# A change to a kernel

A Trainium2 kernel in raw Bass. Each change is traced through the code before it is run; then its result is given, and at the end why.

## The inputs

From the reference program:

~~~python
kernel_name = 'mk_decoder_preln_d2_seqx_r8_129f4d'
~~~

The reference program's inputs, by name, type and shape:

~~~text
x: float32 [8, 128, 256]
ctx_2048: float32 [8, 128, 256]
L0_attn_wq_sem: float32 [256, 1024]
L0_attn_wk_sem: float32 [256, 1024]
L0_attn_wq_geo: float32 [256, 1024]
L0_attn_wk_geo: float32 [256, 1024]
L0_attn_wv: float32 [256, 2048]
L0_attn_wo: float32 [2048, 256]
L0_attn_gate_logit: float32 [16]
L0_ffn_w1: float32 [1024, 256]
L0_ffn_w2: float32 [256, 1024]
L1_attn_Wq: float32 [2048, 256]
L1_attn_Wk: float32 [2048, 256]
L1_attn_Wv: float32 [2048, 256]
L1_attn_Wg: float32 [2048, 256]
L1_attn_Wo: float32 [256, 2048]
L1_attn_Ws1: float32 [16, 256]
L1_attn_Ws2: float32 [1024, 16]
L1_attn_bs2: float32 [1024]
L1_attn_g_norm_weight: float32 [128]
L1_ffn_wq_gate: int32 [704, 256]
L1_ffn_s_gate: float32 [704]
L1_ffn_wq_up: int32 [704, 256]
L1_ffn_s_up: float32 [704]
L1_ffn_wq_down: int32 [256, 704]
L1_ffn_s_down: float32 [256]
~~~

## The kernel

This version passes the check below. Parts that the changes do not touch are left out, as marked.

~~~python
import numpy as np
import concourse.bass as bass
from concourse import mybir
from contextlib import ExitStack
F32 = mybir.dt.float32
F32R = mybir.dt.float32r
BF16 = mybir.dt.bfloat16
I32 = mybir.dt.int32
ALU = mybir.AluOpType
ACT = mybir.ActivationFunctionType
AX = mybir.AxisListType
B, S, D = 8, 128, 256
KT = D // 128
N = B * S
HB = B // 2
HN = HB * S
H = 16
PAIRS = H // 2
EPS = 1e-5
MASKED = -1e9
MAGIC = 1.5 * 2.0 ** 23
CLAMP = 32.0
FF0 = 1024
# ... lines 24 to 29 stand in the diff
def hold(eng, sem, pair, per, off, k):
    value = after(pair, per, off, k)
    if isinstance(value, int) and value <= 0:
        return
    eng.wait_ge(sem, value)
# ... lines 35 to 46 left out
class Norm:
    def __init__(self, nc, ctx, sb, sem, x, banks, ident):
        self.x, self.banks, self.ident = x, banks, ident
# ... lines 50 to 65 left out
    def vector_stats(self, dve, r, half):
# ... lines 67 to 73 left out
        dve.tensor_scalar(self.var_eps[:, mine], self.mv[:, mine, 1], EPS, None, ALU.add).then_inc(self.var_ready, 1)
# ... lines 75 to 78 left out
    def vector_apply(self, dve, r, half):
        dve.wait_ge(self.rstd_ready, 2 * r + half + 1)
        for b in range(half * HB, (half + 1) * HB):
            dve.tensor_scalar(self.xn[:, b, :], self.x[:, b, :], self.mv[:, b, 0:1], self.rstd[:, b:b + 1],
                              ALU.subtract, ALU.mult).then_inc(self.xn_ready, 1)
# ... lines 84 to 91 left out
    def scalar(self, act, turns, half):
        for j in range(2 * half, 2 * half + 2):
            act.wait_ge(self.turned, turns * HB + j + 1)
            act.activation(self.hi[:, :, j * 256:(j + 1) * 256],
                           self.banks[4 + j][:, :].rearrange("p (k n) -> p k n", k=KT), ACT.Copy).then_inc(self.hi_ready, 1)
    def vector_low(self, dve, q, half):
        for j in range(2 * half, 2 * half + 2):
            dve.wait_ge(self.hi_ready, q * HB + j + 1)
            dve.tensor_tensor(self.lo[:, :, j * 256:(j + 1) * 256],
                              self.banks[4 + j][:, :].rearrange("p (k n) -> p k n", k=KT),
                              self.hi[:, :, j * 256:(j + 1) * 256].bitcast(F32), ALU.subtract).then_inc(self.lo_ready, 1)
def split_product(pe, out, w_hi, w_lo, x_hi, x_lo):
    passes = [(w, x) for kt in range(KT) for w, x in ((w_hi(kt), x_hi(kt)), (w_hi(kt), x_lo(kt)), (w_lo(kt), x_hi(kt)))]
    for i, (w, x) in enumerate(passes):
        last = pe.matmul(out, w, x, start=(i == 0), stop=(i == len(passes) - 1))
    return last
def decoder(nc, a, out):
    outer = ExitStack()
    with outer:
        def tensors(stack, prefix=""):
            def sb(name, shape, dt=F32):
                return stack.enter_context(nc.sbuf_tensor(prefix + name, shape, dt))
            return sb
        def sem(name):
            return outer.enter_context(nc.semaphore(name))
        sb = tensors(outer)
        banks = [outer.enter_context(nc.psum_tensor(f"bank{i}", [128, 512], F32)) for i in range(8)]
        x = sb("x", [128, B, D])
        ctx = sb("ctx", [128, B, D])
        ctxT = sb("ctxT", [128, KT, N])
        ident = sb("ident", [128, 128])
# ... lines 123 to 128 stand in the diff
        const_in = sem("const_in")
        x_in = sem("x_in")
        ctx_in = sem("ctx_in")
        const_ready = sem("const_ready")
        def masks(dve):
# ... lines 134 to 139 stand in the diff
        kept = {}
        def slot_weights(stack):
# ... lines 142 to 156 stand in the diff
        slot_hi_done = sem("a1_w_hi")
        slot_lo_done = sem("a1_w_lo")
# ... lines 159 to 162 left out
        def swiglu_weights(stack):
            sb = tensors(stack, "f1_")
            for n in ("gate", "up"):
                kept.update({f"{n}_int": sb(f"{n}_int", [128, KT, HID], I32), f"{n}_hi": sb(f"{n}_hi", [128, KT, HID], F32R),
# ... lines 167 to 177 left out
        sb = tensors(early, "x0_")
# ... lines 179 to 185 left out
        def semantic_attention(st):
            sb = tensors(st, "a0_")
            QK0, OUT, QK1, V = range(4)
            w_raw = sb("w_raw", [128, 2048])
            w_hi = sb("w_hi", [128, 2048], F32R)
            w_lo = sb("w_lo", [128, 2048], F32R)
# ... lines 192 to 211 left out
            PROJ, SC, PT, OO = banks[0:4], banks[4:6], banks[6], banks[7]
# ... lines 213 to 225 left out
            cleared = sem("a0_cleared")
# ... lines 227 to 240 left out
            with nc.Block() as block:
# ... lines 242 to 304 left out
                def _(act):
# ... lines 306 to 318 left out
                    def step(p, c, proj, attn, tail, more):
# ... lines 320 to 324 left out
                        def exps(e):
                            hold(act, maxed, p, 2, c - 1, e)
                            hold(act, turned, p, 2, c - 2, e)
                            for b in range(HB):
                                last = act.activation(probs[e][:, b, :], SC[e][:, b * 128:(b + 1) * 128], ACT.Exp,
                                                      bias=nmax[e][:, b:b + 1], accum_out=rsum[e][:, b:b + 1])
# ... lines 331 to 469 left out
                def _(pe):
                    pe.wait_ge(const_in, 6 * 16)
                    norm.tensor(pe, 0, 0)
                    def step(p, c, proj, attn, tail, more):
                        h = 1 - c
                        def project_qk(k):
# ... lines 476 to 486 left out
                            cols = slice(c * HN, (c + 1) * HN)
# ... lines 488 to 490 left out
                        def project_v(j):
# ... lines 492 to 494 left out
                            for b in range(2):
                                t0 = (c * HB + 2 * j + b) * S
# ... lines 497 to 500 left out
                        def scores(e):
                            hold(pe, rotated, p, 4, c - 1, 3)
                            for b in range(HB):
                                cols = slice(b * S, (b + 1) * S)
# ... lines 505 to 522 left out
                        def project_out(j):
# ... lines 524 to 530 left out
                            for b in range(2):
                                t0 = (2 * j + b) * S
# ... lines 533 to 576 left out
        def sigmoid_cross(st):
# ... lines 578 to 582 left out
            SC, OO = banks[4:6], banks[6:8]
# ... lines 584 to 591 left out
            with nc.Block() as block:
# ... lines 593 to 606 left out
                def _(dve):
# ... lines 608 to 613 left out
                    def ternary(i):
# ... lines 615 to 620 left out
                        dve.tensor_scalar(w_round[:, :], w_round[:, :], MAGIC, 1.0, ALU.subtract, ALU.min).then_inc(rounding, 1)
                        dve.wait_ge(rounding, 3 * i + 2)
                        dve.tensor_scalar(w_ternary[:, i, :], w_round[:, :], -1.0, None, ALU.max).then_inc(rounding, 1)
                    for j in range(B // 2):
                        dve.wait_ge(mixed, j + 1)
                        xs = x[:, 2 * j:2 * j + 2, :]
                        dve.tensor_tensor(xs, xs, OO[j % 2][:, :].rearrange("p (b n) -> p b n", b=2), ALU.add).then_inc(added, 1)
# ... lines 628 to 665 left out
        def ternary_ffn(st):
            sb = tensors(st, "f0_")
            row = lambda n: sb(n, [128, B])
            amax, clipped, inv, scale1, back1 = (row(n) for n in ("amax", "clipped", "inv", "scale1", "back1"))
# ... lines 670 to 690 left out
            chain = sem("f0_quantize_chain")
            h_turned = sem("f0_h_turned")
# ... lines 693 to 719 stand in the diff
                                           ALU.subtract).then_inc(slot_lo_done, 1)
                @block.scalar
                def _(act):
                    def copy_rows(j):
                        act.wait_ge(x_turned, j + 1)
                        act.activation(xqT[:, :, j * 512:(j + 1) * 512],
                                       XT[j][:, :].bitcast(BF16).rearrange("p (k n) -> p k n", k=KT), ACT.Copy).then_inc(x_evac, 1)
                    copy_rows(0)
                    def step(p, c, begin, quantize, finish, more):
# ... lines 729 to 738 left out
                        if quantize:
                            hold(act, h_turned, p, 1, c - 1, 0)
# ... lines 741 to 748 stand in the diff
                @block.vector
                def _(dve):
                    dve.tensor_scalar(mean127[:, :], w_mean[:, :], 1.0 / 127.0, None, ALU.mult).then_inc(prep, 1)
                    def quantize_rows(half):
                        mine, done = slice(half * HB, (half + 1) * HB), 1 + 5 * half
                        dve.wait_ge(norm.xn_ready, 2 * B + (half + 1) * HB)
                        dve.tensor_reduce(amax[:, mine], norm.xn[:, mine, :], AX.X, ALU.max, apply_absolute_value=True).then_inc(prep, 1)
                        dve.wait_ge(prep, done + 1)
                        dve.tensor_scalar(clipped[:, mine], amax[:, mine], EPS, None, ALU.max).then_inc(prep, 1)
                        dve.wait_ge(prep, done + 2)
                        dve.reciprocal(inv[:, mine], clipped[:, mine]).then_inc(prep, 1)
                        dve.tensor_scalar(back1[:, mine], clipped[:, mine], mean127[:, 0:1], None, ALU.mult).then_inc(prep, 1)
# ... lines 761 to 763 left out
                        for b in range(half * HB, (half + 1) * HB):
                            dve.tensor_scalar(x_round[:, b, :], norm.xn[:, b, :], scale1[:, b:b + 1], MAGIC,
                                              ALU.mult, ALU.add).then_inc(xrounded, 1)
                        for b in range(half * HB, (half + 1) * HB):
                            dve.wait_ge(xrounded, b + 1)
                            dve.tensor_scalar(xq[:, b, :], x_round[:, b, :], MAGIC, None, ALU.subtract).then_inc(xq_ready, 1)
                    quantize_rows(0)
                    def step(p, c, begin, quantize, finish, more):
                        if begin:
                            hold(dve, gelu_done, p, 1, c - 2, 0)
                            dve.tensor_copy(back_now[c][:, :], back1[:, bass.ds(p * 2 + c, 1)]).then_inc(back_set, 1)
# ... lines 775 to 778 left out
                        if quantize:
                            o = 1 - c
                            hold(dve, gelu_done, p, 1, c - 1, 0)
                            dve.tensor_reduce(h_amax[o][:, :], hidden[o][:, :], AX.X, ALU.max, apply_absolute_value=True).then_inc(chain, 1)
# ... lines 783 to 790 left out
                            dve.tensor_scalar(hidden[o][:, :], hidden[o][:, :], h_scale[o][:, :], MAGIC, ALU.mult, ALU.add).then_inc(chain, 1)
                            hold(dve, chain, p, 6, c - 1, 4)
                            hold(dve, h_turned, p, 1, c - 2, 0)
                            dve.tensor_scalar(hq[o][:, :], hidden[o][:, :], MAGIC, None, ALU.subtract).then_inc(chain, 1)
# ... lines 795 to 798 left out
                        if finish:
                            hold(dve, down, p, 1, c - 2, 0)
                            xs = x[:, bass.ds(p * 2 + (c - 2), 1), :].rearrange("p o n -> p (o n)")
                            dve.scalar_tensor_tensor(out=xs, in0=YY[c][:, 0:D], scalar=h_back[c][:, :], in1=xs,
                                                     op0=ALU.mult, op1=ALU.add).then_inc(added, 1)
# ... lines 804 to 840 left out
        def slot_attention(st):
            sb = tensors(st, "a1_")
# ... lines 843 to 849 stand in the diff
            gate = [sb(f"gate{c}", [128, HB, 256]) for c in range(2)]
# ... lines 851 to 856 stand in the diff
            qz = sb("qz", [128, 2 * HB, M])
            okmax = sb("okmax", [128, 2 * HB])
            qsum = sb("qsum", [128, 2 * HB])
            qinv = sb("qinv", [128, HB, 2])
            qzT = sb("qzT", [128, HN])
            w2T = [sb(f"w2T{e}", [128, HN]) for e in range(2)]
# ... lines 863 to 867 left out
            ogT = [sb(f"ogT{e}", [128, HN]) for e in range(2)]
            ogT_hi = [sb(f"ogT_hi{e}", [128, HN], F32R) for e in range(2)]
            ogT_lo = [sb(f"ogT_lo{e}", [128, HN], F32R) for e in range(2)]
# ... lines 871 to 873 left out
            PROJ, AUX, AA, MIX, OO = banks[0:3], banks[3], banks[4:6], banks[6], banks[7]
            RANK = [banks[3], banks[6]]
# ... lines 876 to 881 stand in the diff
            vg_evac = sem("a1_vg_evac")
            gated = sem("a1_gated")
# ... lines 884 to 894 stand in the diff
            ok_chain = sem("a1_ok_chain")
            ok_exp = sem("a1_ok_exp")
# ... lines 897 to 922 left out
            with nc.Block() as block:
                @block.sync
                def _(sp):
                    with sp.Fori(1, PAIRS) as p:
                        sp.wait_ge(lo_done, p * 4)
                        sp.dma_start(w_raw[:, :], a["w1"][bass.ds(p, 1)].rearrange("o p n -> (o p) n")).then_inc(w_in, 16)
                    sp.wait_ge(lo_done, PAIRS * 4)
                    sp.dma_start(w_raw[:, 2048:2560], a["w1"][PAIRS][:, 2048:2560]).then_inc(w_in, 16)
                @block.gpsimd
                def _(pool):
                    norm.pool(pool, 3, 1)
                    def step(p, c, proj, attn, tail, more):
                        h = 1 - c
                        def split_low(i, ahead=0, count=None):
                            pool.wait_ge(hi_done, (p + ahead) * 4 + (i if count is None else count) + 1)
                            pool.tensor_tensor(part(w_lo, i), part(w_raw, i), part(w_hi, i).bitcast(F32), ALU.subtract).then_inc(lo_done, 1)
                        def output_low(e):
                            hold(pool, out_hi, p, 2, c - 2, e)
                            pool.tensor_tensor(ogT_lo[e][:, :], ogT[e][:, :], ogT_hi[e][:, :].bitcast(F32), ALU.subtract).then_inc(out_lo, 1)
# ... lines 942 to 964 left out
                        if proj:
# ... lines 966 to 973 left out
                            if c == 1:
                                if more:
                                    split_low(S_QK1, 1)
                                split_low(S_OUT, 1, count=None if more else 0)
# ... lines 978 to 983 left out
                def _(act):
                    norm.scalar(act, 1, 0)
# ... lines 986 to 993 stand in the diff
                        def split_high(i, ahead=0):
                            act.wait_ge(w_in, (p + ahead) * 16 + 16)
                            hold(act, projected, p, 8, 2 * ahead - 1, (1, 3, 4, 7)[i])
                            act.activation(part(w_hi, i), part(w_raw, i), ACT.Copy).then_inc(hi_done, 1)
                        def swap_halves(k):
# ... lines 999 to 1001 left out
                            act.activation(sw[0:64, :], bank[64:128, :], ACT.Copy)
                            act.activation(sw[64:128, :], bank[0:64, :], ACT.Copy).then_inc(halves_swapped, 1)
                        def copy_vg(b):
                            hold(act, projected, p, 8, c, 4 + b)
                            hold(act, o_full, p, 2, c - 2, 1)
                            hold(act, gated, p, 4, c, b - 2)
                            act.activation(v[c][:, b, :], PROJ[(4 + b) % 3][:, 0:256], ACT.Copy)
# ... lines 1009 to 1019 stand in the diff
                        def copy_qzT():
                            hold(act, qz_turned, p, 1, c - 1, 0)
                            hold(act, a_full, p, 4, c - 2, 3)
                            act.activation(qzT[:, :], MIX[:, :], ACT.Copy).then_inc(qz_evac, 1)
                        def copy_out(e):
                            hold(act, o_full, p, 2, c - 1, e)
                            hold(act, out_turned, p, 2, c - 2, e)
                            act.activation(og[e][:, :, :], by_batch(OO[:, :]), ACT.Copy).then_inc(o_copied, 1)
# ... lines 1028 to 1034 left out
                        def copy_ogT(e):
                            hold(act, out_turned, p, 2, c - 2, e)
                            act.activation(ogT[e][:, :], MIX[:, :], ACT.Copy, scale=gain_half[:, :]).then_inc(out_evac, 1)
                        def output_high(e):
                            hold(act, out_evac, p, 2, c - 2, e)
                            act.activation(ogT_hi[e][:, :], ogT[e][:, :], ACT.Copy).then_inc(out_hi, 1)
# ... lines 1041 to 1046 stand in the diff
                            exp_ok()
                        if tail:
                            output_high(0)
# ... lines 1050 to 1055 left out
                        if proj:
                            if c == 0 and not is_first(p, c):
                                split_high(S_VG)
                            if c == 1 and more:
                                split_high(S_QK0, 1)
                            if is_first(p, c):
                                norm.scalar(act, 1, 1)
# ... lines 1063 to 1069 stand in the diff
                        if attn:
                            copy_out(0)
# ... lines 1072 to 1081 left out
                @block.vector
                def _(dve):
# ... lines 1084 to 1089 stand in the diff
                            hold(dve, halves_swapped, p, 4, c, k)
                            hold(dve, a_full, p, 4, c - 2, k // 2)
                            dve.tensor_tensor(by_batch(qk[c][k // 2][k % 2][:, :]), by_batch(PROJ[k % 3][:, :]),
                                              rope1[:, 0:1, :].to_broadcast([128, HB, S]), ALU.mult).then_inc(qk_read, 1)
                        def add_sine(k):
# ... lines 1095 to 1097 left out
                            dve.tensor_tensor(dst[:, :], dst[:, :], swapped[k][:, :], ALU.add).then_inc(rotated, 1)
                        def causal(k):
                            hold(dve, a_full, p, 4, c - 1, k)
                            if k < 2:
                                hold(dve, ok_full, p, 1, c - 2, 0)
# ... lines 1103 to 1106 left out
                            keep = mask_t[:, :].unsqueeze(1).to_broadcast([128, HB, 128])
                            if k < 2:
                                dve.scalar_tensor_tensor(out=dst, in0=src, scalar=128.0 ** -0.5, in1=keep,
                                                         op0=ALU.mult, op1=ALU.mult).then_inc(a_evac, 1)
                            else:
# ... lines 1112 to 1122 stand in the diff
                            hold(dve, ok_full, p, 1, c - 1, 0)
                            hold(dve, qz_ready, p, 1, c - 2, 0)
                            dve.tensor_tensor(ok[:, :, :], groups(MIX[:, :]), enz[h][:, :, :, :].rearrange("p b e m -> p (b e) m"),
                                              ALU.mult).then_inc(ok_chain, 1)
                            hold(dve, ok_chain, p, 3, c - 1, 0)
                            dve.tensor_reduce(okmax[:, :], ok[:, :, :], AX.X, ALU.max).then_inc(ok_chain, 1)
                            hold(dve, ok_chain, p, 3, c - 1, 1)
                            dve.tensor_tensor(ok[:, :, :], ok[:, :, :], okmax[:, :].unsqueeze(2).to_broadcast([128, 2 * HB, M]),
                                              ALU.subtract).then_inc(ok_chain, 1)
                        def sum_slots():
                            hold(dve, ok_exp, p, 1, c - 1, 0)
                            dve.tensor_reduce(qsum[:, :], ok[:, :, :], AX.X, ALU.add).then_inc(q_inv, 1)
# ... lines 1135 to 1138 left out
                        def silu(b):
                            hold(dve, vg_evac, p, 4, c, b)
                            hold(dve, og_ready, p, 2, c - 2, 1)
                            dve.scalar_tensor_tensor(out=gate[c][:, b, :], in0=tanh[b % 2][:, :], scalar=1.0,
                                                     in1=PROJ[(4 + b) % 3][:, 256:512], op0=ALU.add, op1=ALU.mult).then_inc(gated, 1)
                        def mean():
                            hold(dve, squared, p, 2, c - 1, 1)
                            hold(dve, rms_done, p, 1, c - 2, 0)
                            dve.tensor_scalar(mean_eps[:, :, :], ssum[:, :, :], 1.0 / 128, EPS, ALU.mult, ALU.add).then_inc(mean_done, 1)
                        def residual(j):
                            hold(dve, summed, p, 2, c - 2, j)
                            xs = x[:, HB * c + 2 * j:HB * c + 2 * j + 2, :]
                            dve.tensor_tensor(xs, xs, OO[:, :].rearrange("p (b n) -> p b n", b=2), ALU.add).then_inc(added, 1)
# ... lines 1152 to 1158 left out
                        if proj:
                            clip()
# ... lines 1161 to 1170 stand in the diff
                        if attn:
                            causal(2)
# ... lines 1173 to 1202 left out
                def _(pe):
                    norm.tensor(pe, 3, 0)
                    def slot_rank(c):
                        pe.wait_ge(norm.lo_ready, HB + 2 * c + 2)
# ... lines 1207 to 1213 stand in the diff
                        h = 1 - c
                        def project_qk(k):
# ... lines 1216 to 1226 left out
                            cols = slice(c * HN, (c + 1) * HN)
                            split_product(pe, PROJ[k % 3][:, :],
                                          lambda kt: w4(w_hi)[:, kt, e, is_k, :], lambda kt: w4(w_lo)[:, kt, e, is_k, :],
                                          lambda kt: norm.hi[:, kt, cols], lambda kt: norm.lo[:, kt, cols]).then_inc(projected, 1)
                        def project_vg(b):
# ... lines 1232 to 1237 left out
                            t0 = (c * HB + b) * S
                            split_product(pe, PROJ[(4 + b) % 3][:, :],
# ... lines 1240 to 1262 stand in the diff
                            for b in range(HB):
                                cols = slice(b * S, (b + 1) * S)
                                last = pe.matmul(AA[e][:, cols], qk[h][e][1][:, cols], qk[h][e][0][:, cols], start=True, stop=True)
                            last.then_inc(a_full, 1)
                        def into_slots():
                            hold(pe, a_evac, p, 4, c - 1, 1)
                            hold(pe, qz_evac, p, 1, c - 2, 0)
                            hold(pe, enz_ready, p, 1, c - 1, 0)
# ... lines 1271 to 1274 left out
                            last.then_inc(ok_full, 1)
# ... lines 1276 to 1281 left out
                        def out_of_slots(e):
# ... lines 1283 to 1286 left out
                            for b in range(HB):
                                cols = slice(b * S, (b + 1) * S)
                                last = pe.matmul(AA[e][:, cols], esT[h][rows, cols], qzT[rows, cols], start=True, stop=True)
                            last.then_inc(a_full, 1)
# ... lines 1291 to 1312 left out
                        def project_out(j):
# ... lines 1314 to 1320 left out
                            for b in range(2):
                                t0 = (2 * j + b) * S
                                passes = [(o, w, e) for e in range(2) for o, w in ((ogT_hi, w_hi), (ogT_hi, w_lo), (ogT_lo, w_hi))]
                                for i, (o, w, e) in enumerate(passes):
                                    last = pe.matmul(OO[:, b * 256:(b + 1) * 256], o[e][:, t0:t0 + S], wo(w)[:, e, :],
# ... lines 1326 to 1331 left out
                            slot_scores()
                            project_qk(0)
# ... lines 1334 to 1340 stand in the diff
                            project_qk(1)
                        if is_first(p, c):
                            norm.tensor(pe, 3, 1)
                        if tail:
                            turn_out(1)
                        if proj:
# ... lines 1347 to 1352 stand in the diff
                            project_qk(3)
                        if attn:
                            out_of_slots(0)
                        if tail:
# ... lines 1357 to 1364 stand in the diff
                            project_vg(0)
                        if attn:
# ... lines 1367 to 1375 left out
        def causal_cross(st):
            sb = tensors(st, "x1_")
            HD = D // H
            GH = 4
            GROUPS = H // GH
# ... lines 1381 to 1390 left out
            QT, SC, PT, OO = banks[4:8], banks[0:4], banks[4:6], banks[6:8]
# ... lines 1392 to 1423 left out
            with nc.Block() as block:
                @block.sync
                def _(sp):
                    sp.dma_start(head_rows[:, :], a["head_rows"]).then_inc(rows_in, 16)
                    sp.dma_start(kept["gate_int"][:, :, :], a["ffn1_gate"]).then_inc(ffn1_in, 16)
                    sp.dma_start(kept["up_int"][:, :, :], a["ffn1_up"]).then_inc(ffn1_in, 16)
                    full = 128 * (len(HC) - 1)
                    d_int = kept["d_int"]
                    for n in ("gate", "up"):
                        sp.dma_start(kept[f"s_{n}"][:, 0:len(HC) - 1], a[f"s_{n}_full"]).then_inc(ffn1_down_in, 16)
                        sp.dma_start(kept[f"s_{n}"][0:HC[-1], len(HC) - 1:len(HC)], a[f"s_{n}_last"]).then_inc(ffn1_down_in, 16)
                    sp.dma_start(d_int[:, 0:len(HC) - 1, :], a["ffn1_down"][0:full, :].rearrange("(m p) n -> p m n", p=128)).then_inc(ffn1_down_in, 16)
                    sp.dma_start(d_int[0:HC[-1], len(HC) - 1, :], a["ffn1_down"][full:HID, :]).then_inc(ffn1_down_in, 16)
                    sp.dma_start(kept["d_scale"][:, :], a["s_down"].unsqueeze(0).to_broadcast([128, D])).then_inc(ffn1_down_in, 16)
# ... lines 1438 to 1532 left out
                def _(pe):
# ... lines 1534 to 1537 left out
                    def step(p, c, begin):
                        def scores(g):
                            kt, at = g // 2, (g % 2) * GH
# ... lines 1541 to 1571 left out
        def swiglu(st):
            sb = tensors(st, "f1_")
            names = ("gate", "up")
            w_hi, w_lo, s_in = ({n: kept[k.format(n)] for n in names} for k in ("{}_hi", "{}_lo", "s_{}"))
# ... lines 1576 to 1578 left out
            PROJ, YY = banks[0:4], banks[4:8]
# ... lines 1580 to 1585 left out
            with nc.Block() as block:
# ... lines 1587 to 1626 left out
                def _(pe):
                    norm.tensor(pe, 5, 0)
                    pe.wait_ge(ffn1_lo_done, 2)
                    for u, (c, m) in enumerate(units):
                        r, cols = HC[m], slice(c * HN, (c + 1) * HN)
# ... lines 1632 to 1637 left out
                        for i, n in enumerate(names):
                            split_product(pe, PROJ[2 * (u % 2) + i][0:r, :],
                                          lambda kt: w_hi[n][:, kt, m * 128:m * 128 + r], lambda kt: w_lo[n][:, kt, m * 128:m * 128 + r],
                                          lambda kt: norm.hi[:, kt, cols], lambda kt: norm.lo[:, kt, cols]).then_inc(projected, 1)
                        if m == len(HC) - 1:
                            pe.wait_ge(gated, (c + 1) * len(HC))
                            pe.wait_ge(ffn1_down_ready, 2)
                            for j in range(2 * c, 2 * c + 2):
                                for b in range(2):
                                    t0 = (2 * (j % 2) + b) * S
# ... lines 1648 to 1651 left out
        def store(st):
            stored = sem("stored")
            with nc.Block() as block:
                @block.sync
                def _(sp):
                    sp.dma_start(out.rearrange("b t d -> t b d"), x[:, :, :]).then_inc(stored, 16)
                    sp.wait_ge(stored, 16)
# ... lines 1659 to 1671 left out
def tables():
    f = np.float32
    ident = np.eye(128, dtype=f)
    row, col = np.arange(128)[:, None], np.arange(128)[None, :]
    mask = np.where(col <= row, 0, MASKED).astype(f)
    mask_t = (row <= col).astype(f)
# ... lines 1678 to 1682 left out
    one, zero = np.ones((64, S), f), np.zeros((64, S), f)
# ... lines 1684 to 1689 left out
def layout(i):
    def heads(w, n):
        return w.reshape(KT, 128, PAIRS, 2, n)
    q = np.concatenate([heads(i["L0_attn_wq_sem"], 64), heads(i["L0_attn_wq_geo"], 64)], -1)
    k = np.concatenate([heads(i["L0_attn_wk_sem"], 64), heads(i["L0_attn_wk_geo"], 64)], -1)
    qk = np.stack([q, k], 4).transpose(2, 1, 0, 3, 4, 5).reshape(PAIRS, 128, 1024)
    def with_output_rows(*parts):
        *first, wo = parts
        wo = wo.reshape(PAIRS, 2, 128, D).transpose(0, 2, 1, 3).reshape(PAIRS, 128, 2 * D)
        first = np.concatenate(first, -1)
        return np.concatenate([np.concatenate([first, first[:1]]), np.concatenate([wo[:1], wo])], -1)
    v = i["L0_attn_wv"].reshape(KT, 128, PAIRS, 256).transpose(2, 1, 0, 3).reshape(PAIRS, 128, 512)
    qk1 = np.stack([i[n].T.reshape(KT, 128, PAIRS, 2, 128) for n in ("L1_attn_Wq", "L1_attn_Wk")], 4)
# ... lines 1703 to 1708 stand in the diff
        scales[f"s_{n}_full"] = i[f"L1_ffn_s_{n}"][:full].reshape(-1, 128).T
        scales[f"s_{n}_last"] = i[f"L1_ffn_s_{n}"][full:, None]
# ... lines 1711 to 1718 stand in the diff
            "s_down": i["L1_ffn_s_down"],
            "gain": i["L1_attn_g_norm_weight"],
            "ffn0_w1": i["L0_ffn_w1"].T.reshape(KT, 128, FF0).transpose(1, 0, 2).reshape(128, 2048),
            "ffn0_w2": i["L0_ffn_w2"].T.reshape(FF0 // 128, 128, D).transpose(1, 0, 2).reshape(128, 2048)}
def kernel(**inputs):
    import concourse.bacc as bacc
    from concourse.bass_utils import run_bass_kernel_spmd as run
    arrays = {n: np.ascontiguousarray(v) for n, v in {**layout({n: np.asarray(v) for n, v in inputs.items()}), **tables()}.items()}
# ... lines 1727 to 1732 left out
~~~

## The check

Each version is built for the chip and then run in the instruction-level simulator with its race detector on. The run must end, and the outputs must be finite and agree with the reference within bounds. A version can fail by a data race, a semaphore race, a deadlock, NaN or inf, wrong values, a read of memory that it has not written, or a refusal by the build. The simulator fills memory that was never written with NaN and refuses most reads of bytes that still belong to an earlier tile.

## Change 1, to the kernel above

~~~diff
--- before.py
+++ after.py
@@ -24,6 +24,8 @@
 HID = 704
 HC = [min(128, HID - m) for m in range(0, HID, 128)]
 M = 64
+RANK_ROWS = 16
+GROUPS, GROUP = 3, 32
 ZERO_POINT = 128.0
 def after(pair, per, off, k):
     return pair * (2 * per) + (off * per + k + 1)
@@ -123,6 +125,8 @@
         ident_h = sb("ident_h", [128, 128], BF16)
         mask_h = sb("mask_h", [128, 128], BF16)
         mask_t = sb("mask_t", [128, 128])
+        mask_r = sb("mask_r", [128, 128], F32R)
+        one_rows = sb("one_rows", [128, 1])
         rope0 = sb("rope0", [128, 3, 128])
         rope1 = sb("rope1", [128, 2, 128])
         norm = Norm(nc, outer, sb, sem, x, banks, ident)
@@ -134,6 +138,8 @@
             dve.wait_ge(const_in, 6 * 16)
             dve.tensor_copy(ident_h[:, :], ident[:, :]).then_inc(const_ready, 1)
             dve.tensor_copy(mask_h[:, :], mask_f[:, :]).then_inc(const_ready, 1)
+            dve.tensor_copy(mask_r[:, :], mask_t[:, :]).then_inc(const_ready, 1)
+            dve.tensor_reduce(one_rows[:, :], ident[:, RANK_ROWS:GROUPS * GROUP:GROUP], AX.X, ALU.add).then_inc(const_ready, 1)
         mask_f = sb("mask_f", [128, 128])
         w_ternary = sb("w_ternary", [128, 2, 2048], BF16)
         w_mean = sb("w_mean", [128, 2])
@@ -142,15 +148,16 @@
             sb = tensors(stack, "a1_")
             C = 2560
             kept.update(w_raw=sb("w_raw", [128, C]), w_hi=sb("w_hi", [128, C], F32R), w_lo=sb("w_lo", [128, C], F32R),
-                        ws1_f=sb("ws1_f", [128, KT, 128]),
-                        ws1_hi=sb("ws1_hi", [128, KT, 128], F32R), ws1_lo=sb("ws1_lo", [128, KT, 128], F32R),
-                        ws2=sb("ws2", [128, H * M]),
+                        ws1_f=sb("ws1_f", [128, KT, STACK]),
+                        ws1_hi=sb("ws1_hi", [128, KT, STACK], F32R), ws1_lo=sb("ws1_lo", [128, KT, STACK], F32R),
+                        ws2_f=sb("ws2_f", [STACK, H * M]), ws2=sb("ws2", [STACK, H * M], F32R),
                         gain=sb("gain", [128, 1]), gain_half=sb("gain_half", [128, 1]))
-        BIAS = 32
+        STACK = GROUPS * GROUP
         slot_w_in = sem("a1_w_in")
         side_in = sem("a1_side_in")
         gain_in = sem("a1_gain_in")
-        cleared = sem("a1_cleared")
+        ws2_hi_done = sem("a1_ws2_hi")
+        ws2_done = sem("a1_ws2")
         ws1_hi_done = sem("a1_ws1_hi")
         ws1_lo_done = sem("a1_ws1_lo")
         gain_done = sem("a1_gain")
@@ -693,27 +700,26 @@
             h_evac = sem("f0_h_evac")
             down = sem("f0_down")
             added = sem("f0_added")
-            w_raw, w_hi, w_lo, ws1_f, ws1_hi, ws1_lo, ws2, gain, gain_half = (
-                kept[n] for n in ("w_raw", "w_hi", "w_lo", "ws1_f", "ws1_hi", "ws1_lo", "ws2", "gain", "gain_half"))
+            w_raw, w_hi, w_lo, ws1_f, ws1_hi, ws1_lo, ws2_f, ws2, gain, gain_half = (
+                kept[n] for n in ("w_raw", "w_hi", "w_lo", "ws1_f", "ws1_hi", "ws1_lo", "ws2_f", "ws2", "gain", "gain_half"))
             with nc.Block() as block:
                 @block.sync
                 def _(sp):
                     sp.dma_start(w_raw[:, :], a["w1"][0]).then_inc(slot_w_in, 16)
                     sp.dma_start(gain[:, :], a["gain"].unsqueeze(1)).then_inc(gain_in, 16)
-                    sp.wait_ge(cleared, 2)
-                    sp.dma_start(ws1_f[:, :, 0:16], a["ws1"]).then_inc(side_in, 16)
-                    sp.dma_start(ws2[0:16, :], a["ws2"]).then_inc(side_in, 16)
-                    sp.dma_start(ws2[BIAS:BIAS + 1, :], a["bs2"].unsqueeze(0)).then_inc(side_in, 16)
+                    sp.dma_start(ws1_f[:, :, :], a["ws1"]).then_inc(side_in, 16)
+                    sp.dma_start(ws2_f[:, :], a["ws2"]).then_inc(side_in, 16)
                 @block.gpsimd
                 def _(pool):
-                    pool.memset(ws1_f[:, :, :], 0.0).then_inc(cleared, 1)
-                    pool.memset(ws2[:, :], 0.0).then_inc(cleared, 1)
                     norm.pool(pool, 2, 1)
                     pool.wait_ge(gain_in, 16)
                     pool.tensor_scalar(gain_half[:, :], gain[:, :], 0.5, None, ALU.mult).then_inc(gain_done, 1)
                     norm.pool(pool, 3, 0)
                     pool.wait_ge(ws1_hi_done, 1)
                     pool.tensor_tensor(ws1_lo[:, :, :], ws1_f[:, :, :], ws1_hi[:, :, :].bitcast(F32), ALU.subtract).then_inc(ws1_lo_done, 1)
+                    pool.wait_ge(ws2_hi_done, 1)
+                    low = slice(GROUP, 2 * GROUP)
+                    pool.tensor_tensor(ws2[low, :], ws2_f[low, :], ws2[low, :].bitcast(F32), ALU.subtract).then_inc(ws2_done, 1)
                     for i in (S_QK0, S_QK1, S_OUT):
                         pool.wait_ge(slot_hi_done, i + 1)
                         pool.tensor_tensor(slot_part(w_lo, i), slot_part(w_raw, i), slot_part(w_hi, i).bitcast(F32),
@@ -741,8 +747,9 @@
                             act.activation(hqT[1 - c][:, :, :], HT[1 - c][:, :].bitcast(BF16).rearrange("p (k n) -> p k n", n=S),
                                            ACT.Copy).then_inc(h_evac, 1)
                     over_three(act, B // 2, step)
-                    act.wait_ge(side_in, 48)
+                    act.wait_ge(side_in, 32)
                     act.activation(ws1_hi[:, :, :], ws1_f[:, :, :], ACT.Copy).then_inc(ws1_hi_done, 1)
+                    act.activation(ws2[:, :], ws2_f[:, :], ACT.Copy).then_inc(ws2_hi_done, 1)
                     act.wait_ge(slot_w_in, 16)
                     for i in range(4):
                         act.activation(slot_part(w_hi, i), slot_part(w_raw, i), ACT.Copy).then_inc(slot_hi_done, 1)
@@ -843,7 +850,8 @@
             w_raw, w_hi, w_lo, ws1_hi, ws1_lo, ws2, gain_half = (
                 kept[n] for n in ("w_raw", "w_hi", "w_lo", "ws1_hi", "ws1_lo", "ws2", "gain_half"))
             w_in, hi_done, lo_done, part = slot_w_in, slot_hi_done, slot_lo_done, slot_part
-            s1T = sb("s1T", [128, N])
+            s1_f = sb("s1_f", [STACK, HN])
+            s1T = sb("s1T", [STACK, N], F32R)
             qk = [[[sb(f"{n}T{c}{e}", [128, HN]) for n in "qk"] for e in range(2)] for c in range(2)]
             swapped = [sb(f"swapped{i}", [128, HN]) for i in range(4)]
             v = [sb(f"v{c}", [128, HB, 256]) for c in range(2)]
@@ -851,6 +859,9 @@
             tanh = [sb(f"tanh{i}", [128, 256]) for i in range(2)]
             es = [sb(f"es{c}", [128, HB, 2, M]) for c in range(2)]
             esT = [sb(f"esT{c}", [128, HN]) for c in range(2)]
+            ws2_pair = sb("ws2_pair", [STACK, 128], F32R)
+            es_hi = sb("es_hi", [128, HN], F32R)
+            es_lo = sb("es_lo", [128, HN], F32R)
             enz = [sb(f"enz{c}", [128, HB, 2, M]) for c in range(2)]
             aT = [sb(f"aT{e}", [128, HN]) for e in range(2)]
             ok = sb("ok", [128, 2 * HB, M])
@@ -876,6 +887,8 @@
             groups = lambda t: t.rearrange("p (g m) -> p g m", m=M)
             by_batch = lambda t: t.rearrange("p (b t) -> p b t", b=HB)
             low_rank = sem("a1_low_rank")
+            s1_evac = sem("a1_s1_evac")
+            s1_hi = sem("a1_s1_hi")
             s1_ready = sem("a1_s1")
             projected = sem("a1_projected")
             qk_read = sem("a1_qk_read")
@@ -884,11 +897,13 @@
             halves_swapped = sem("a1_halves_swapped")
             sine_done = sem("a1_sine_done")
             rotated = sem("a1_rotated")
+            picked = sem("a1_ws2_picked")
             slots = sem("a1_slots")
             clipped = sem("a1_clipped")
-            es_ready = sem("a1_es")
+            esT_ready = sem("a1_esT")
+            es_copied = sem("a1_es")
+            es_low = sem("a1_es_low")
             enz_ready = sem("a1_enz")
-            esT_ready = sem("a1_esT")
             a_full = sem("a1_a_full")
             a_evac = sem("a1_a_evac")
             ok_full = sem("a1_ok_full")
@@ -986,8 +1001,12 @@
                     act.wait_ge(gain_done, 1)
                     def copy_low_rank(c):
                         act.wait_ge(low_rank, c + 1)
-                        act.activation(s1T[:, c * HN:(c + 1) * HN], RANK[c][:, :], ACT.Identity,
-                                       bias=ident[:, BIAS:BIAS + 1]).then_inc(s1_ready, 1)
+                        if c:
+                            act.wait_ge(s1_ready, c)
+                        act.activation(s1_f[:, :], RANK[c][0:STACK, :], ACT.Identity,
+                                       bias=one_rows[0:STACK, :]).then_inc(s1_evac, 1)
+                        act.wait_ge(s1_evac, c + 1)
+                        act.activation(s1T[:, c * HN:(c + 1) * HN], s1_f[:, :], ACT.Copy).then_inc(s1_hi, 1)
                     copy_low_rank(0)
                     def step(p, c, proj, attn, tail, more):
                         h = 1 - c
@@ -1009,11 +1028,13 @@
                             act.activation(tanh[b % 2][:, :], PROJ[(4 + b) % 3][:, 256:512], ACT.Tanh, scale=0.5).then_inc(vg_evac, 1)
                         def exp_slots():
                             hold(act, clipped, p, 1, c, 0)
-                            act.activation(es[c][:, :, :, :], es[c][:, :, :, :], ACT.Exp).then_inc(es_ready, 1)
-                        def copy_esT():
-                            hold(act, slots, p, 3, c, 2)
-                            hold(act, a_full, p, 4, c - 2, 3)
-                            act.activation(esT[c][:, :], AUX[:, :], ACT.Copy).then_inc(esT_ready, 1)
+                            act.activation(esT[c][:, :], esT[c][:, :], ACT.Exp).then_inc(esT_ready, 1)
+                        def copy_es():
+                            hold(act, slots, p, 3, c, 1)
+                            hold(act, ok_full, p, 1, c - 2, 0)
+                            act.activation(es[c][:, :, :, :].rearrange("p b e m -> p (b e m)"), AUX[:, :], ACT.Copy).then_inc(es_copied, 1)
+                            hold(act, slots, p, 3, c - 1, 2)
+                            act.activation(es_hi[:, :], AUX[:, :], ACT.Copy).then_inc(es_copied, 1)
                         def exp_ok():
                             hold(act, ok_chain, p, 3, c - 1, 2)
                             act.activation(ok[:, :, :], ok[:, :, :], ACT.Exp).then_inc(ok_exp, 1)
@@ -1041,6 +1062,7 @@
                         if proj:
                             exp_slots()
                             swap_halves(0)
+                            copy_es()
                         if tail:
                             copy_ogT(0)
                         if attn:
@@ -1063,7 +1085,6 @@
                                 copy_low_rank(1)
                             swap_halves(2)
                             swap_halves(3)
-                            copy_esT()
                             if c == 1 and more:
                                 split_high(S_QK1, 1)
                             copy_vg(0)
@@ -1084,6 +1105,15 @@
                     norm.vector_stats(dve, 3, 1)
                     norm.vector_low(dve, 1, 0)
                     norm.vector_apply(dve, 3, 1)
+                    def low_rank_low(c):
+                        dve.wait_ge(s1_hi, c + 1)
+                        low, cols = slice(2 * GROUP, STACK), slice(c * HN, (c + 1) * HN)
+                        dve.tensor_tensor(s1T[low, cols], s1_f[low, :], s1T[low, cols].bitcast(F32), ALU.subtract).then_inc(s1_ready, 1)
+                    low_rank_low(0)
+                    def pick_weights(pair):
+                        dve.tensor_copy(ws2_pair[:, :], ws2[:, bass.ds(pair * 128, 128)]).then_inc(picked, 1)
+                    dve.wait_ge(ws2_done, 1)
+                    pick_weights(0)
                     def step(p, c, proj, attn, tail, more):
                         h = 1 - c
                         def times_cosine(k):
@@ -1112,11 +1142,17 @@
                                 dve.tensor_tensor(dst, src, keep, ALU.mult).then_inc(a_evac, 1)
                         def clip():
                             hold(dve, slots, p, 3, c, 0)
-                            hold(dve, ok_full, p, 1, c - 2, 0)
-                            dve.tensor_scalar(es[c][:, :, :, :].rearrange("p b e m -> p (b e m)"), AUX[:, :], -CLAMP, CLAMP,
-                                              ALU.max, ALU.min).then_inc(clipped, 1)
+                            hold(dve, a_full, p, 4, c - 2, 3)
+                            dve.tensor_scalar(esT[c][:, :], AUX[:, :], -CLAMP, CLAMP, ALU.max, ALU.min).then_inc(clipped, 1)
+                            if c == 1 and more:
+                                pick_weights(p + 1)
+                        def low_es():
+                            hold(dve, es_copied, p, 2, c, 1)
+                            hold(dve, slots, p, 3, c - 1, 2)
+                            dve.tensor_tensor(es_lo[:, :], es[c][:, :, :, :].rearrange("p b e m -> p (b e m)"), es_hi[:, :].bitcast(F32),
+                                              ALU.subtract).then_inc(es_low, 1)
                         def invert_sum():
-                            hold(dve, slots, p, 3, c, 1)
+                            hold(dve, slots, p, 3, c, 2)
                             hold(dve, qz_ready, p, 1, c - 2, 0)
                             dve.reciprocal(enz[c][:, :, :, :].rearrange("p b e m -> p (b e m)"), AUX[:, :]).then_inc(enz_ready, 1)
                         def shift_ok():
@@ -1161,10 +1197,12 @@
                         if attn:
                             shift_ok()
                         if proj:
+                            low_es()
                             times_cosine(0)
                             times_cosine(1)
                             if is_first(p, c):
                                 norm.vector_low(dve, 1, 1)
+                                low_rank_low(1)
                             invert_sum()
                         if tail:
                             residual(0)
@@ -1207,7 +1245,7 @@
                         if c == 0:
                             pe.wait_ge(ws1_lo_done, 1)
                         cols = slice(c * HN, (c + 1) * HN)
-                        split_product(pe, RANK[c][:, :], lambda kt: ws1_hi[:, kt, :], lambda kt: ws1_lo[:, kt, :],
+                        split_product(pe, RANK[c][0:STACK, :], lambda kt: ws1_hi[:, kt, :], lambda kt: ws1_lo[:, kt, :],
                                       lambda kt: norm.hi[:, kt, cols], lambda kt: norm.lo[:, kt, cols]).then_inc(low_rank, 1)
                     slot_rank(0)
                     def step(p, c, proj, attn, tail, more):
@@ -1240,23 +1278,23 @@
                                           lambda kt: norm.hi[:, kt, t0:t0 + S], lambda kt: norm.lo[:, kt, t0:t0 + S],
                                           lambda kt: wvg(w_hi)[:, kt, :], lambda kt: wvg(w_lo)[:, kt, :]).then_inc(projected, 1)
                         def slot_scores():
-                            hold(pe, esT_ready, p, 1, c - 1, 0)
+                            hold(pe, enz_ready, p, 1, c - 1, 0)
                             if isinstance(p, int) and p == 0:
                                 pe.wait_ge(s1_ready, c + 1)
+                            if c == 0:
+                                pe.wait_ge(picked, p + 1)
+                            pe.matmul(AUX[:, :], ws2_pair[:, :], s1T[:, c * HN:(c + 1) * HN],
+                                      start=True, stop=True).then_inc(slots, 1)
+                        def turn_slots():
+                            hold(pe, esT_ready, p, 1, c, 0)
                             for b in range(HB):
-                                t0 = (c * HB + b) * S
-                                last = pe.matmul(AUX[:, b * S:(b + 1) * S], s1T[:, t0:t0 + S], ws2[:, bass.ds(p * 128, 128)],
-                                                 start=True, stop=True)
+                                cols = slice(b * S, (b + 1) * S)
+                                last = pe.transpose(AUX[:, cols], esT[c][:, cols], ident[:, :])
                             last.then_inc(slots, 1)
                         def running_sum():
-                            hold(pe, es_ready, p, 1, c, 0)
-                            pe.matmul(AUX[:, :], mask_t[:, :], es[c][:, :, :, :].rearrange("p b e m -> p (b e m)"),
-                                      start=True, stop=True).then_inc(slots, 1)
-                        def turn_slots():
-                            hold(pe, enz_ready, p, 1, c, 0)
-                            for b in range(HB):
-                                last = pe.transpose(AUX[:, b * S:(b + 1) * S], es[c][:, b, :, :].rearrange("p e m -> p (e m)"), ident[:, :])
-                            last.then_inc(slots, 1)
+                            hold(pe, es_low, p, 1, c, 0)
+                            pe.matmul(AUX[:, :], mask_r[:, :], es_hi[:, :], start=True, stop=False)
+                            pe.matmul(AUX[:, :], mask_r[:, :], es_lo[:, :], start=False, stop=True).then_inc(slots, 1)
                         def scores(e):
                             hold(pe, rotated, p, 4, c - 1, 2 * e + 1)
                             hold(pe, a_evac, p, 4, c - 2, 2 + e)
@@ -1334,7 +1372,7 @@
                         if attn:
                             into_slots()
                         if proj:
-                            running_sum()
+                            turn_slots()
                         if tail:
                             turn_out(0)
                         if proj:
@@ -1347,6 +1385,7 @@
                             project_qk(2)
                             if is_first(p, c):
                                 slot_rank(1)
+                            running_sum()
                         if attn:
                             turn_weights()
                         if proj:
@@ -1357,8 +1396,6 @@
                             project_out(0)
                         if attn:
                             out_of_slots(1)
-                        if proj:
-                            turn_slots()
                         if tail:
                             project_out(1)
                         if proj:
@@ -1703,6 +1740,8 @@
     qk1 = qk1.transpose(2, 1, 0, 3, 4, 5).reshape(PAIRS, 128, 1024)
     vg1 = np.stack([i[n].T.reshape(KT, 128, PAIRS, 256) for n in ("L1_attn_Wv", "L1_attn_Wg")], 3)
     vg1 = vg1.transpose(2, 1, 0, 3, 4).reshape(PAIRS, 128, 1024)
+    def groups(w):
+        return np.tile(np.pad(w, ((0, GROUP - len(w)), (0, 0))), (GROUPS, 1))
     full = 128 * (HID // 128)
     scales = {}
     for n in ("gate", "up"):
@@ -1711,8 +1750,8 @@
     return {"x": i["x"], "ctx": i["ctx_2048"], "w0": with_output_rows(qk, v, i["L0_attn_wo"]),
             "gate_logit": i["L0_attn_gate_logit"],
             "w1": with_output_rows(qk1, vg1, i["L1_attn_Wo"].T),
-            "ws1": i["L1_attn_Ws1"].T.reshape(KT, 128, 16).transpose(1, 0, 2),
-            "ws2": i["L1_attn_Ws2"].T, "bs2": i["L1_attn_bs2"],
+            "ws1": groups(i["L1_attn_Ws1"]).reshape(-1, KT, 128).transpose(2, 1, 0),
+            "ws2": groups(np.concatenate([i["L1_attn_Ws2"].T, i["L1_attn_bs2"][None]])),
             "ffn1_gate": i["L1_ffn_wq_gate"].T.reshape(KT, 128, HID).transpose(1, 0, 2),
             "ffn1_up": i["L1_ffn_wq_up"].T.reshape(KT, 128, HID).transpose(1, 0, 2),
             "ffn1_down": i["L1_ffn_wq_down"].T, **scales,
~~~

### Trace

1. The hunks, in order.
- Constants `RANK_ROWS = 16`, `GROUPS, GROUP = 3, 32`.
- New `mask_r` (F32R) and `one_rows`; `masks` writes both, adding two `const_ready` increments.
- `ws1_*` become `[128, 2, 96]`; `ws2_f` and `ws2` (F32R) are `[96, 1024]`; `cleared` goes, `ws2_hi_done` and `ws2_done` come.
- f0: two whole-tensor DMAs (`side_in` 32), no memsets; ACT rounds `ws2`, Pool subtracts on rows 32:64.
- a1: `s1_f`, F32R `s1T`, `ws2_pair`, `es_hi`, `es_lo`, five new semaphores.
- ACT: `copy_low_rank` in two stages, `exp_slots` on `esT`, `copy_es` replaces `copy_esT`.
- DVE: `low_rank_low`, `pick_weights`, `clip` into `esT`, `low_es`, `invert_sum` on k=2.
- PE: `slots` order becomes scores, turn, running sum, all in AUX (bank 3).
- Host: `groups` stacks three padded copies.

2. Is `one_rows` right? Columns 16, 48, 80 of `ident` are summed, giving ones on partitions 16, 48, 80. The host puts `bs2` at row 16 of each 32-row group (16 + 1 rows, padded by 15). `ws1` columns 16..31 of each group are zero padding, so RANK row 16 is 0 and the bias makes it 1. Bias row and one row coincide.

3. Does the stacked product give the split product? `ws2` holds (hi, lo, hi): Pool replaces rows 32:64 by `ws2_f - ws2`. `s1T` holds (hi, hi, lo): `low_rank_low` replaces rows 64:96. Contracting over 96 rows gives hi·hi + lo·hi + hi·lo. In group 2, row 80 of `s1T` is 1 − 1 = 0, so the bias enters as hi + lo once. The result is `ws2_pair.T @ s1T`, shape [128 = (e m), 512], which is the `esT` layout; transposing each 128-column block yields `es` as (b, e, m). Layouts agree.

4. Do the extra `const_ready` increments disturb waits? The first two increments still come from `ident_h` and `mask_h`, in DVE queue order, so waits on 1 or 2 keep their meaning. The waits themselves are left out. `mask_r` and `one_rows` are written in `masks` and first read in the a1 block; the call of `masks` is left out. `mask_t` is read after `dve.wait_ge(const_in, 6 * 16)`.

5. The removed memsets took `sp.wait_ge(cleared, 2)` with them. Both DMAs now fill `ws1_f` and `ws2_f` entirely: `ws1` is (96,2,128) transposed to (128,2,96), `ws2` is (96,1024). ACT waits `side_in` 32, the full count of two DMAs. Pool's in-place subtract follows `pool.wait_ge(ws2_hi_done, 1)`, and its three operands all start at partition 32. DVE reads `ws2` after `dve.wait_ge(ws2_done, 1)`.

6. Low-rank chain. c=0: ACT writes `s1_f` (`s1_evac` 1), waits for it, writes `s1T` (`s1_hi` 1); DVE waits `s1_hi` 1 and raises `s1_ready` 1. c=1: `act.wait_ge(s1_ready, c)` stops `s1_f` being overwritten under DVE's read, and through `s1_hi` under ACT's own. PE reads `s1T` after `s1_ready >= c + 1`. RANK[0] is AUX; the first `slot_scores` overwrites it only after `s1_ready` 1, which follows the ACT evacuation. The DVE inputs both start at partition 64.

7. AUX chain, with step t = 2p + c and a hold meaning t-relative value. `slots` reaches 3t+1, 3t+2, 3t+3.
- t=0: scores (1) → `clip` waits 1 → `exp_slots` waits `clipped` 1 → `turn_slots` waits `esT_ready` 1, raises 2 → `copy_es` waits 2, raises `es_copied` 1, 2 → `low_es` waits 2 → `running_sum` waits `es_low` 1, raises 3 → `invert_sum` waits 3, raises `enz_ready` 1.
- t=1: scores wait `enz_ready` 1, then 4, 5, 6.
- t=7 (p=3, c=1): `enz_ready` 7, `slots` 22, 23, 24, `es_copied` 16.
- t=15: `slots` 46 to 48, `es_copied` 32.
Each PE write of bank 3 follows the completion of the last reader, and readers are ACT alone or DVE alone at any time. No bank conflict arises.

8. Overwrites of reused buffers.
- `esT[c]`: read by `out_of_slots` at step t−1 for the data of t−2; `hold(dve, a_full, p, 4, c - 2, 3)` is the wait the old `copy_esT` used, now on the new writer. The earlier transposes are covered by `slots` 3t+1.
- `es[c]`: `hold(act, ok_full, p, 1, c - 2, 0)` moved with the writer. Its DVE reader `low_es(t−2)` precedes `es_low`, the running sum, and `slots` 3t+2.
- `es_hi`, `es_lo` (single): both writers hold `slots` at 3(t−1)+3, the previous running sum.
- `ws2_pair`: `pick_weights(p + 1)` sits in `clip` at c=1, after the wait on `slots` 3t+1, the last matmul reading pair p. PE waits `picked >= p + 1` at c=0: 1 at p=0, 8 at p=7; the picks total 1 + 7 when `more` is false on the last pair. The c=1 matmul follows that wait in PE's stream.

9. Can the new order deadlock? ACT now blocks in `copy_es` until PE's `turn_slots`. PE before it: scores, `project_qk(0)`, `into_slots`. `into_slots` needs `a_evac` of the first two `causal` calls of this step, `qz_evac` of the previous step, `enz_ready` t. The old `running_sum` stood at the same place; the question is whether those `causal` calls need ACT work placed after `copy_es`. Their printed waits are `a_full` and `ok_full`, both PE; the lines placing `causal(0)`, `causal(1)` are left out, and `shift_ok` already depended on `into_slots` directly after `clip`.
DVE `low_es` follows `shift_ok` and needs only `copy_es`. `times_cosine(0)` needs `swap_halves(0)`, before `copy_es`; `times_cosine(1)` follows in ACT. PE reaches `running_sum` after `project_qk(1)`, `turn_out`, `project_qk(2)`, which use PROJ[1], PROJ[2]; `invert_sum` waits on it, so these must need no DVE work after `invert_sum`. The old `invert_sum` came before `residual(0)` too; the waits of `project_qk` and `turn_out` are left out. At t=0: `norm.tensor(pe, 3, 1)`, ACT `norm.scalar(1)`, DVE `vector_low(1)`, PE `slot_rank(1)`, ACT `copy_low_rank(1)`, DVE `low_rank_low(1)`, while `running_sum` needs only `es_low` 1, raised earlier. The printed lines form no cycle.

10. Legality and space. Every new F32R matmul operand (`ws2_pair`, `s1T`, `mask_r`, `es_hi`, `es_lo`) is written by an engine instruction with F32R output, and each matmul pairs F32R with F32R. The stationary operand is now the static `ws2_pair`; the register offset sits on a DVE source. Output is 512 fp32 columns, one bank. The F32R matmul into `RANK[c][0:96]` has `start` on its first pass only; the Trainium skill, PSUM, states that such a matmul clears the written quadrants, here partitions 0 to 95, exactly those read. On a 96-row contraction or 96-column F32R output the Trainium skill does not say more. SBUF grows per partition by 512 + 4 − 768 + 4096 + 2048 + 512 + 4096 = 10500 bytes; the total cannot be formed from the printed lines.

11. Weighing. No printed line yields a race, an unwritten read or a wrong layout. The open points are build acceptance of the 96-wide F32R operands and of 10.5 KB more SBUF, then a cycle through unprinted waits. The riskiest new access is the overwrite of the single `ws2_pair` by `pick_weights(p + 1)`, closed by `hold(dve, slots, p, 3, c, 0)` and `pe.wait_ge(picked, p + 1)`. The version is expected to pass.

Verdict before the run: it passes the check (chance of passing: 66 in 100).

### Result

The version failed with a data race.

~~~text
RaceCondition: Serialization hazard (Pool instruction with Q7 core 2 reading SBUF partitions 32-47 then Pool instruction with Q7 core 0 reading SBUF partitions 32-47): the earlier instruction is Pool instruction #146 and engine Pool is only synchronized with Pool instructions through #142 when the current instruction issues; two Q7 cores both reading, or both writing, the same 16 SBUF partitions at the same time can corrupt data and hang the Pool engine (seen on trn2 hardware). Make the Pool engine wait for the earlier instruction's completion before it issues the current one.
Earlier instruction:
I-1974 :  PL TensorTensor wait:S[a1_ws1_hi]>=1 out=[dt.float32r@a1_ws1_lo_set:[[192, 128], [1, 192]]] in=[dt.float32@a1_ws1_f_set:[[192, 128], [1, 192]], dt.float32@a1_ws1_hi_set:[[192, 128], [1, 192]]] op=AluOpType.subtract  update:S[a1_ws1_lo]++1
Current instruction:
I-1976 :  PL TensorTensor wait:S[a1_ws2_hi]>=1 out=[dt.float32r@a1_ws2_set+32768:[[1024, 32], [1, 1024]]] in=[dt.float32@a1_ws2_f_set+32768:[[1024, 32], [1, 1024]], dt.float32@a1_ws2_set+32768:[[1024, 32], [1, 1024]]] op=AluOpType.subtract  update:S[a1_ws2]++1
~~~

## Trying a fix

The message names two Pool subtractions, #146 and a current one that issues with Pool synchronized only through #142. The earlier is I-1974, `ws1_lo`, on 128 partitions, so Q7 core 2 reads 32-47. The current is I-1976, new in change 1: `low = slice(GROUP, 2 * GROUP)` starts at partition 32, and cores are counted from there, so core 0 reads 32-47. `pool.wait_ge(ws2_hi_done, 1)` follows ACT, not Pool's own `ws1_lo` work. A repair here is to make Pool wait for `ws1_lo_done` before I-1976. The same slip stands directly behind it: the `slot_part(w_lo, i)` subtractions presumably cover all 128 partitions again, and `slot_hi_done` orders nothing against the `ws2` subtraction, so a wait for `ws2_done` or an explicit drain belongs before the loop. Waits keep the required row range and start partition.

~~~diff
--- before.py
+++ after.py
@@ -719,6 +719,8 @@
                     pool.tensor_tensor(ws1_lo[:, :, :], ws1_f[:, :, :], ws1_hi[:, :, :].bitcast(F32), ALU.subtract).then_inc(ws1_lo_done, 1)
                     pool.wait_ge(ws2_hi_done, 1)
+                    pool.wait_ge(ws1_lo_done, 1)
                     low = slice(GROUP, 2 * GROUP)
                     pool.tensor_tensor(ws2[low, :], ws2_f[low, :], ws2[low, :].bitcast(F32), ALU.subtract).then_inc(ws2_done, 1)
+                    pool.wait_ge(ws2_done, 1)
                     for i in (S_QK0, S_QK1, S_OUT):
                         pool.wait_ge(slot_hi_done, i + 1)
~~~

Both waits name semaphores raised once, by the Pool instruction directly before, so they order the core mapping change from 0-based to 32-based and back. Neither waits on later work, so no cycle is added, and no count or space changes. The remaining risk is a fault hidden behind this stop: the a1 block with its reordered `slots` chain, F32R operands and left-out waits has not been reached. The traced counts hold, so passing is more likely than not. Chance of passing: 76 in 100.

The patched version passed the check.

The run confirms both waits together; it tested neither alone, and the patched version was not run on a chip. The patch cures the fault: Pool now waits for real completions. It gives up only the overlap between Q7 cores across the two boundaries around the `ws2` subtract. That the `slot_part` subtracts cover all 128 partitions is a guess at left-out lines, so the need for the second wait is not proven.

## Why change 1 failed

The rule that decides comes from the message: two Q7 cores must not both read, or both write, the same 16 partitions at once, here even in different tensors. The Trainium skill, GPSIMD Engine Reference, states that consecutive Pool instructions are no barrier between cores. In the passing kernel the `ws1_lo` subtract was followed by the `slot_part` subtracts, likely over all 128 partitions, so each core kept its own. The message says that the hazard was seen on trn2 hardware.

The trace in hindsight. Step 5 is true in what it says but stopped short: "Pool's in-place subtract follows `pool.wait_ge(ws2_hi_done, 1)`, and its three operands all start at partition 32." It checked the ACT producer and the agreement of the operands, and did not ask whether Pool neighbours sharing no tensor need ordering. No step looked at those neighbours. The change of start partition was the sign.

Step 11 is therefore false in "No printed line yields a race", and it named the wrong riskiest access. The counts of steps 7 and 8 and the 10500 bytes of step 10 recount correctly. The trace named no second fault. Its open points, build acceptance and a cycle of waits, did not stop the patched version, which differs from the failing one only by the two waits.

To carry over. When two Pool compute instructions have operands that start at different partitions and overlap in partitions, different Q7 cores can serve the same 16 partitions, whichever tensors they touch. Check that Pool waits for the completion of the earlier one, which need not be the instruction directly before, ahead of issuing the later one. Where all operands start at the same partition, each core keeps its own partitions and this hazard does not arise.
